# A change to a kernel

A Trainium2 kernel in raw Bass. Each change is traced through the code before it is run; then its result is given, and at the end why.

## The inputs

From the reference program:

~~~python
kernel_name = 'mk_flamingo_gated_d4_seqx_r8_c46f9c'
~~~

The reference program's inputs, by name, type and shape:

~~~text
x: float32 [8, 256, 128]
ctx_1024: float32 [8, 256, 128]
mask_BxS2_ik0: int32 [8, 256]
g_xattn: float32 [4]
g_ffn: float32 [4]
L0_xattn_Wq: float32 [128, 128]
L0_xattn_bq: float32 [128]
L0_xattn_Wk: float32 [128, 128]
L0_xattn_bk: float32 [128]
L0_xattn_Wv: float32 [128, 128]
L0_xattn_bv: float32 [128]
L0_xattn_Wo: float32 [128, 128]
L0_xattn_bo: float32 [128]
L0_ffn_base_w: float32 [128, 128]
L0_ffn_base_b: float32 [128]
L0_ffn_lora_A: float32 [8, 128, 16]
L0_ffn_lora_B: float32 [8, 16, 128]
L0_ffn_router_w: float32 [8, 128]
L0_ffn_router_b: float32 [8]
L1_xattn_Wq: float32 [128, 128]
L1_xattn_Wk: float32 [128, 128]
L1_xattn_Wv: float32 [128, 128]
L1_xattn_bv: float32 [128]
L1_xattn_Wo: float32 [128, 128]
L1_xattn_bo: float32 [128]
L1_ffn_router_w: float32 [64, 128]
L1_ffn_e_bias: float32 [64]
L1_ffn_Wg: float32 [64, 128, 64]
L1_ffn_Wu: float32 [64, 128, 64]
L1_ffn_Wd: float32 [64, 64, 128]
L1_ffn_SWg: float32 [128, 128]
L1_ffn_SWu: float32 [128, 128]
L1_ffn_SWd: float32 [128, 128]
L2_xattn_w_q: float32 [128, 128]
L2_xattn_w_k: float32 [128, 128]
L2_xattn_w_v: float32 [128, 128]
L2_xattn_w_o: float32 [128, 128]
L2_ffn_router_w: float32 [128, 14]
L2_ffn_w1: float32 [14, 128, 256]
L2_ffn_b1: float32 [14, 256]
L2_ffn_w2: float32 [14, 256, 128]
L2_ffn_b2: float32 [14, 128]
L3_xattn_Wq: float32 [128, 128]
L3_xattn_Wk: float32 [128, 128]
L3_xattn_Wv: float32 [128, 128]
L3_xattn_Wo: float32 [128, 128]
L3_xattn_bq: float32 [128]
L3_xattn_bk: float32 [128]
L3_xattn_bv: float32 [128]
L3_xattn_bo: float32 [128]
L3_ffn_q_w: float32 [128, 128]
L3_ffn_q_b: float32 [128]
L3_ffn_k_w: float32 [128, 64]
L3_ffn_k_b: float32 [64]
L3_ffn_v_w: float32 [128, 64]
L3_ffn_v_b: float32 [64]
L3_ffn_o_w: float32 [128, 128]
L3_ffn_o_b: float32 [128]
L3_ffn_router_w: float32 [128, 8]
L3_ffn_router_b: float32 [8]
L3_ffn_w1: float32 [8, 128, 256]
L3_ffn_b1: float32 [8, 256]
L3_ffn_w2: float32 [8, 256, 128]
L3_ffn_b2: float32 [8, 128]
~~~

## The kernel

This version passes the check below. Parts that the changes do not touch are left out, as marked.

~~~python
from contextlib import ExitStack
import concourse.bass as bass
from concourse import mybir
F32 = mybir.dt.float32
F16 = mybir.dt.float16
BF16 = mybir.dt.bfloat16
I32 = mybir.dt.int32
ACT = mybir.ActivationFunctionType
ALU = mybir.AluOpType
AX = mybir.AxisListType
P = 128
B, S, D = 8, 256, 128
T = B * S
NT = T // P
CH = 512
NC = T // CH
H, DH = 16, 8
EPS = 1e-5
BIG = float(2.0 ** 100)
# ... lines 20 to 32 left out
MOE = [
    dict(E=8, J=1, f=ACT.Identity),
    dict(E=64, J=32, f=ACT.Silu),
    dict(E=14, J=28, f=ACT.Gelu),
    dict(E=8, J=16, f=ACT.Gelu),
# ... lines 38 to 42 left out
W_OFF, n = {}, 0
for _l in range(5):
    for _k in "qkvo":
        W_OFF[_k, _l] = n
        n += D
for _k in ("base", "loraA", "loraB"):
    W_OFF[_k] = n
# ... lines 50 to 53 left out
W_N = n
# ... lines 55 to 72 left out
for _k, _w in (("base", D), (("r", 0), 8), (("r", 3), 8), ("ebias", 64), ("g", 8)):
    R_OFF[_k] = n
    n += _w
R_N = n
# ... lines 77 to 85 stand in the diff
        def sb(name, shape, dt=F32):
            return ctx.enter_context(nc.sbuf_tensor(name, shape, dt))
        def sem(name):
# ... lines 89 to 95 stand in the diff
        xh = ao[:].bitcast(F16).rearrange("p (a t) -> p a t", a=2)
        wp = sb("wp", [P, W_N])
        wf = sb("wf", [P, WF])
        cols = sb("cols", [P, C_N])
        rows = sb("rows", [P, R_N])
        b2 = sb("b2", [28, 2, D])
        b2h = sb("b2h", [28, 2, 2, D], F16)
        ident = sb("ident", [P, P])
        identh = sb("identh", [P, P], F16)
        maskq = sb("maskq", [P, 2, 3, P], BF16)
        place = sb("place", [P, 2, P], BF16)
        sel = sb("sel", [P, 2 * T], F16)
        before = sb("before", [P, P], F16)
# ... lines 109 to 115 stand in the diff
        V = sb("V", [P, NT, H, VW])
        stats = sb("stats", [P, NT, 6])
        mom = sb("mom", [P, 6, NT])
        rstd = sb("rstd", [P, NT])
        neghalf = sb("neghalf", [P, NT])
        top = sb("top", [P, NT, 8])
        small = sb("small", [P, 4, NT, 8])
        coefT = sb("coefT", [P, T], F16)
        biasrow = coefT[0:H, :]
        Qs = sb("Qs", [P, 4, 4, S], F16)
        Ks = sb("Ks", [P, 4, 4, S], F16)
# ... lines 127 to 130 left out
        whi = sb("whi", [P, 652], F16)
        work = sb("work", [P, 5248])
        kf = work[:, 0:2048].rearrange("p (k c) -> p k c", k=4)
        parts = work[:, 2048:4096].bitcast(F16).rearrange("p (k a c) -> p k a c", k=4, a=2)
        prob = work[:, 0:4096].rearrange("p (r c) -> p r c", r=8)
        outT = work[:, 4096:5120].rearrange("p (k c) -> p k c", k=2)
        maskf = work[:, 0:1536].rearrange("p (two c m k) -> p two c m k", two=2, c=2, m=3)
        placef = work[:, 1536:2048].rearrange("p (two c k) -> p two c k", two=2, c=2)
        rt = work[:, 0:4096].rearrange("p (r t e) -> p r t e", r=4, t=NT)
        coef = work[:, 4224:5248].bitcast(F16).rearrange("p (t e) -> p t e", t=NT)
        hid = work[:, 0:2048].rearrange("p (r k c) -> p r k c", r=2, k=2)
        hparts = work[:, 2048:4096].bitcast(F16).rearrange("p (r k c) -> p r k c", r=4, k=2)
        yT = work[:, 4096:4608]
# ... lines 144 to 150 stand in the diff
        crows_late = Ks[:].rearrange("p b a t -> p (b a t)").bitcast(F32)[0:64, :].rearrange("p (c k) -> p c k", c=NC)
        weighted_ring = Ks[:].rearrange("p b a t -> p (b a t)").bitcast(F32).rearrange("p (k c) -> p k c", k=4)
# ... lines 153 to 162 stand in the diff
        for l in range(4):
            attention_stage(nc, st, sem, l, dr)
            if l == 3:
                attention_stage(nc, st, sem, 4, dr)
            if l == 2:
                sorted_stage(nc, st, sem, dr)
                continue
            route_stage(nc, st, sem, l, dr)
# ... lines 171 to 180 left out
class StageSemaphores:
    COUNT = 44
# ... lines 183 to 190 left out
    def next_stage(self):
        for s in self.open:
            self.nc.release_semaphore(s)
        last = range(self.first[self.turn], self.first[self.turn] + self.COUNT)
# ... lines 195 to 202 left out
def bc(ap, shape):
    return ap.to_broadcast(shape)
def setup_stage(nc, st, dr, sem):
    ps, x, wp, cols, rows, b2 = (st[k] for k in ("ps", "x", "wp", "cols", "rows", "b2"))
    ao, ctxT, ident, work, xnT = st["ao"], st["ctxT"], st["ident"], st["work"], st["xnT"]
# ... lines 208 to 221 left out
    with nc.Block() as block:
        @block.sync
        def _(sp):
            sp.dma_start(ao[:].rearrange("p (t d) -> p t d", d=D),
                         dr["ctx"].rearrange("b (t p) d -> p (b t) d", p=P)).then_inc(s_ctx, 16)
            sp.dma_start(ident[:], dr["ident"]).then_inc(s_ctx, 16)
            sp.dma_start(maskrow, dr["mask"].rearrange("b (o s) -> o (b s)", o=1)).then_inc(s_keys, 16)
            sp.dma_start(mask16, dr["mask"].rearrange("b (t p) -> (b t) p", p=P)).then_inc(s_keys, 16)
            sp.dma_start(x[:].rearrange("p (t d) -> p t d", d=D),
                         dr["x"].rearrange("b (t p) d -> p (b t) d", p=P)).then_inc(s_x, 16)
            sp.dma_start(work[:, 4224:4352], dr["causal"][:, 1, :]).then_inc(s_strict, 16)
            sp.dma_start(wp[:], dr["wpack"]).then_inc(s_in, 16)
            sp.dma_start(cols[:], dr["cols"]).then_inc(s_in, 16)
            sp.dma_start(rows[:], dr["rows"].partition_broadcast(P)).then_inc(s_in, 16)
            sp.dma_start(b2[:], dr["b2"].rearrange("a e d -> e a d")).then_inc(s_in, 16)
# ... lines 237 to 242 left out
        def _(pe):
# ... lines 244 to 250 left out
            for c in range(NC):
                pe.matmul(ps[:, 4 + c, :], ones, keeprow[:, c * CH:(c + 1) * CH], start=True, stop=True).then_inc(s_spread, 1)
            pe.wait_ge(s_copied, 1)
            pe.transpose(ps[:, 0, 0:NT], keep16, ident[0:16, 0:16]).then_inc(s_q, 1)
            pe.wait_ge(s_copied, 2)
            pe.wait_ge(s_strict, 16)
            pe.transpose(ps[:, 1, 0:P], work[:, 4224:4352], ident[:]).then_inc(s_u, 1)
        @block.gpsimd
        def _(pool):
            pool.memset(krows, -HALF).then_inc(s_krows, 1)
            pool.memset(st["mx"][:], 0.0)
            pool.memset(st["V"][:], 1.0)
            pool.memset(st["zeros"][:], 0.0)
# ... lines 264 to 273 stand in the diff
            pool.wait_ge(s_var, 1)
            pool.tensor_tensor(st["rstd"][:], st["mom"][:, 5, :], st["neghalf"][:], ALU.pow)
        @block.scalar
        def _(act):
            for i in range(4):
                r = slice(32 * i, 32 * i + 32)
                for odd in range(2):
                    act.dma_start(st["maskf"][r, odd], dr["causal"].rearrange(
                        "(c r two) m k -> two r c m k", c=2, two=2)[odd]).then_inc(s_mask, 16)
                    act.dma_start(st["placef"][r, odd], dr["ident"].rearrange(
                        "(c r two) k -> two r c k", c=2, two=2)[odd]).then_inc(s_mask, 16)
            for c in range(NC):
                act.wait_ge(s_t, c + 1)
                act.copy(ctxT[:, c * CH:(c + 1) * CH], ps[:, c, :]).then_inc(s_copied, 1)
# ... lines 288 to 293 left out
        def _(dve):
# ... lines 295 to 297 left out
            dve.memset(st["sel"][0:4, 0:T], HALF).then_inc(s_qrows, 1)
# ... lines 299 to 303 left out
            dve.tensor_copy(st["identh"][:], ident[:])
# ... lines 305 to 308 left out
            dve.tensor_scalar(st["placef"][:, 1], st["placef"][:, 1], float(2.0 ** -40), None,
                              ALU.mult).then_inc(s_scaled, 1)
# ... lines 311 to 321 left out
            dve.tensor_scalar(st["before"][:], ps[:, 1, 0:P], 0.0, None, ALU.is_equal)
            dve.wait_ge(s_in, 64)
            dve.tensor_copy(st["b2h"][:, 0], b2[:])
            dve.drain()
            dve.tensor_tensor(st["b2h"][:, 1], b2[:], st["b2h"][:, 0], ALU.subtract)
# ... lines 327 to 330 left out
def variance(nc, st, dve, at, s_var):
    stats, mom = st["stats"], st["mom"]
# ... lines 333 to 341 left out
    dve.scalar_tensor_tensor(mom[:, 5, at], mom[:, 3, at], 0.25, mom[:, 2, at], ALU.mult, ALU.add).then_inc(s_var, 1)
# ... lines 343 to 349 left out
def inverse_deviation(st, pool, s_var):
    for n, at in enumerate((FIRST_TILES, LAST_TILES)):
        pool.wait_ge(s_var, n + 1)
# ... lines 353 to 367 stand in the diff
    act.copy(st["xnT"][:, c * CH:(c + 1) * CH], st["ps"][:, bank, :]).then_inc(s_xc, 1)
def load_batch(st, queue, b, loaded):
    for dst, src in ((st["Qs"], st["scrQ"]), (st["Ks"], st["scrK"])):
        queue.dma_start(dst[:, b % 4], src[:, :, :, b * S:(b + 1) * S].rearrange("i r a t -> (i r) a t")).then_inc(
            loaded, 16)
def load_experts(nc, st, sp, l, dr):
    for i, k in enumerate(("wg", "wu", "wd") if l == 1 else ("w1", "w2")):
        n = MOE[l]["cols"]
        sp.dma_start(st["wf"][:, i * n:(i + 1) * n], dr[f"L{l}_{k}"]).then_inc(st["wsem"][l], 16)
# ... lines 377 to 380 left out
def ring_places():
    rows_at, turn_at, out_at, place = {}, {}, {}, 0
# ... lines 383 to 395 left out
ROWS_AT, TURN_AT, OUT_AT = ring_places()
STEPS = out_step(3) + 2
PARTS = [("k", 0), ("k", 1), ("q", 0), ("k", 2), ("q", 1), ("k", 3), ("q", 2), ("q", 3)]
def attention_stage(nc, st, sem, a, dr):
# ... lines 400 to 403 left out
    ps, wp, cols, rows, V, kf, parts, biasrow = (
        st[k] for k in ("ps", "wp", "cols", "rows", "V", "kf", "parts", "biasrow"))
    Qs, Ks, prob, ao, outT, rsum, xnT = (st[k] for k in ("Qs", "Ks", "prob", "ao", "outT", "rsum", "xnT"))
    maskq, place, bmax, mx, mxT, ident = (st[k] for k in ("maskq", "place", "bmax", "mx", "mxT", "ident"))
    x, wf, whi, keep = (st[k] for k in ("x", "wf", "whi", "keep"))
# ... lines 409 to 415 left out
    s_xn, s_xt, s_xc, s_var = (sem(f"p{a}_{k}") for k in ("xn", "xt", "xc", "var"))
    projected, high, low, low_masked, kept = (
        sem(f"p{a}_{k}") for k in ("projected", "high", "low", "low_masked", "kept"))
    written = [sem(f"p{a}_written{k}") for k in range(4)]
# ... lines 420 to 430 left out
    layer, first_unit, cut, origin = SPLIT[a]
# ... lines 432 to 449 left out
    with nc.Block() as block:
        @block.tensor
        def _(pe):
            def project(p):
                kind, c = PARTS[p]
# ... lines 455 to 480 left out
            def row_piece(n, i, j):
                slot, at, r = where(n, i)
                bank = 2 * (ROWS_AT[n] % 2) + i
                M, q, k = ps[:, bank, :], Qs[r, slot, at, :], Ks[r, slot, at, :]
# ... lines 485 to 488 left out
                else:
                    c = j - 2
                    kind = maskq[r, c, 0:2, 64 * c:128] if causal == "strict" else \
# ... lines 492 to 496 left out
            def score_piece(m, i, j):
                slot, at, r = where(m, i)
                bank = 4 + (2 * m + i) % 3
                M, q, k = ps[:, bank, :], Qs[r, slot, at, :], Ks[r, slot, at, :]
# ... lines 501 to 504 left out
                else:
                    c = j - 2
                    to = blocks(bank)[:, 0:3:2, 64 * c:64 * c + 64]
                    at = place[r, c:c + 1, 64 * c:64 * c + 64]
# ... lines 509 to 521 left out
            def values(k):
                b, at = k // 4, k % 4
# ... lines 524 to 535 left out
            def turn_sums(u):
# ... lines 537 to 539 left out
                for c in range(4):
                    at = 256 * (c % 2) + 128 * (c // 2)
# ... lines 542 to 746 left out
        def _(pool):
# ... lines 748 to 753 left out
            wparts = wf[:].bitcast(F16).rearrange("p (c two) -> p two c", two=2)
            for u in range(NUNIT):
# ... lines 756 to 770 left out
                at = slice(origin + cut * (u - first_unit),
                           min(origin + cut * (u - first_unit + 1), MOE[layer]["mats"] * MOE[layer]["cols"]))
                part = whi[:, 0:at.stop - at.start]
# ... lines 774 to 782 left out
        def _(sp):
            def write(p):
                kind, c = PARTS[p]
                scr, groups = {"k": (st["scrK"], (0, 2, 1)), "q": (st["scrQ"], (0, 1, 2))}[kind]
                tokens = slice(c * CH, (c + 1) * CH)
                for n, g in enumerate(groups):
# ... lines 789 to 792 left out
                    sp.dma_start(scr[:, 8 * g:8 * g + 8, :, tokens].rearrange("i d a t -> (d a) i t"),
                                 parts[:, p % 4, n // 2, :]).then_inc(written[p % 4], 16)
            def load(b):
                for kind in "kq":
                    p = PARTS.index((kind, b // 2))
                    sp.wait_ge(written[p % 4], 48 * (p // 4 + 1))
# ... lines 799 to 815 left out
            def maxima(u):
                sp.wait_ge(max_turned, u + 1)
                b, half = u // 2, u % 2
                rows_of = Qs[25:128:32, b % 4, 2 * half:2 * half + 2, :].rearrange("i a (c b r) -> i b (a c) r", c=2, b=4)
                for k in range(4):
                    sp.dma_start(rows_of[:, k], mxT[32 * k:32 * k + 4, u % 2]).then_inc(max_in[u % 2], 16)
            for n in range(NPAIR + 2):
# ... lines 823 to 829 stand in the diff
                if n >= 19 and n % 8 == 3 and (n - 19) // 8 + 4 < B:
                    b = (n - 19) // 8 + 4
                    for i in range(2):
                        sp.wait_ge(scored[i], 8 * (b - 3))
# ... lines 834 to 837 left out
def route_stage(nc, st, sem, l, dr):
    ended = sem.next_stage()
    ps, xnT, wp, rows, rt, top, small, coef = (
        st[k] for k in ("ps", "xnT", "wp", "rows", "rt", "top", "small", "coef"))
    E = MOE[l]["E"]
    own = l == 3
    s_xn, s_xt, s_xc = (sem(f"r{l}_{k}") for k in ("xn", "xt", "xc"))
    s_l, s_d, s_a, s_c, s_t = (sem(f"r{l}_{k}") for k in ("logits", "shifted", "exps", "coefs", "turned"))
    lg = ps[:, 0:2, :].rearrange("p b c -> p (b c)")[:, 0:NT * E].rearrange("p (t e) -> p t e", e=E)
    A, Bf, Cf, Df = (rt[:, i, :, 0:E] for i in range(4))
# ... lines 848 to 851 left out
    crows = st["crows"] if l == 1 else st["crows_late"]
    def wide(v, e=E):
        return bc(v.rearrange("p (t o) -> p t o", o=1), [P, NT, e])
    with nc.Block() as block:
        @block.sync
        def _(sp):
            if l >= 1:
                for c in range(NC):
                    sp.wait_ge(s_copied, c + 1)
                    sp.dma_start(st["scrC"][0:E, c * CH:(c + 1) * CH], crows[0:E, c, :]).then_inc(st["s_coef"], 16)
        @block.tensor
        def _(pe):
# ... lines 864 to 866 left out
            for t in range(NT):
                if not own and t % 4 == 0:
                    pe.wait_ge(s_xc, t // 4 + 1)
# ... lines 870 to 918 left out
        def _(dve):
# ... lines 920 to 970 left out
            else:
# ... lines 972 to 980 left out
                dve.tensor_tensor(Bf, A, wide(top[:, :, 0]), ALU.subtract).then_inc(s_d, 1)
# ... lines 982 to 995 left out
            if l != 2:
# ... lines 997 to 1006 left out
                dve.tensor_tensor(Bf, Bf, wide(s1), ALU.mult)
# ... lines 1008 to 1013 left out
            dve.tensor_tensor(coef[:, :, E:2 * E], Bf, coef[:, :, 0:E], ALU.subtract).then_inc(s_c, 1)
def sorted_stage(nc, st, sem, dr):
    ended = sem.next_stage()
# ... lines 1017 to 1030 stand in the diff
        return work[:, at:at + n]
# ... lines 1032 to 1097 stand in the diff
                    pe.wait_ge(second, j // 4 + 1)
                if j >= 3:
                    pe.wait_ge(acted, 2 * (j - 2))
                for b in range(2):
                    for i, (wpart, xpart) in enumerate(PRODUCTS):
                        ins = pe.matmul(ps[:, HB + j % 3, b * P:(b + 1) * P],
                                        wparts[:, wpart, bass.ds(expert[j] + b * P, P)],
# ... lines 1105 to 1123 stand in the diff
            for j in range(TILES + LAGT):
                if j % 4 == 1 and j // 4 + 1 < GROUPS:
                    turn_sorted(j // 4 + 1)
                if j < TILES:
                    do_up(j)
                if j >= LAGT:
                    do_down(j - LAGT)
        @block.scalar
# ... lines 1132 to 1151 stand in the diff
                    first_parts(j // 4 + 1)
                act.wait_ge(up, j + 1)
                if j >= 3:
                    act.wait_ge(split, j - 2)
# ... lines 1156 to 1198 stand in the diff
            dve.tensor_tensor(t1, t1, M, ALU.mult)
            dve.drain()
# ... lines 1201 to 1212 stand in the diff
            dve.wait_ge(exps, 1)
            dve.tensor_reduce(total, Bx, AX.X, ALU.add)
            dve.drain()
# ... lines 1216 to 1227 stand in the diff
                    second_parts(j // 4 + 1)
                dve.wait_ge(acted, 2 * j + 2)
                if j >= 3:
                    dve.wait_ge(down, j - 2)
                dve.tensor_copy(hparts[:, j % 3, 0, :], h32[:, j % 3, :])
                dve.drain()
# ... lines 1234 to 1278 stand in the diff
    E = MOE[0]["E"]
    up, acted, weighed, down = (sem(f"e0_{k}") for k in ("up", "copied", "weighed", "down"))
    s_var = sem("e0_var")
    GB, CB, YB = 0, 2, 4
    g = st["gate"][:, 4:5]
    base, down_w, up_w = (wp[:, W_OFF[k]:W_OFF[k] + D] for k in ("base", "loraB", "loraA"))
    with nc.Block() as block:
# ... lines 1286 to 1290 left out
        def _(pe):
# ... lines 1292 to 1301 left out
            for c in range(NC):
# ... lines 1303 to 1311 left out
                ins.then_inc(down, 1)
        @block.scalar
        def _(act):
            for c in range(NC):
# ... lines 1316 to 1318 left out
                act.copy(hid[:, c % 2, 0, :], ps[:, GB + c % 2, :]).then_inc(acted, 1)
        @block.vector
        def _(dve):
            x3 = x[:].rearrange("p (t d) -> p t d", d=D)
            bias = st["rows"][:, R_OFF["base"]:R_OFF["base"] + D].rearrange("p (o d) -> p o d", o=1)
            dve.scalar_tensor_tensor(x3, bc(bias, [P, NT, D]), g, x3, ALU.mult, ALU.add)
            def weigh(c):
                dve.wait_ge(acted, c + 1)
                if c >= 2:
                    dve.wait_ge(down, c - 1)
                dve.tensor_tensor(hid[:, c % 2, 1, :], hid[:, c % 2, 0, :], ps[:, CB + c % 2, :],
                                  ALU.mult).then_inc(weighed, 1)
            def add(c):
# ... lines 1332 to 1342 left out
def expert_stage(nc, st, sem, l):
    ended = sem.next_stage()
    ps, x, xn, xh, wf, cols, hid, hparts, yT, sel, coefT, b2h = (
        st[k] for k in ("ps", "x", "xn", "xh", "wf", "cols", "hid", "hparts", "yT", "sel", "coefT", "b2h"))
    m_ = MOE[l]
    E, f, N, per = m_["E"], m_["f"], m_["blocks"], 1 if l == 1 else 2
# ... lines 1349 to 1351 left out
    up, acted, weighed, first, second, down = (
        sem(f"e{l}_{k}") for k in ("up", "activated", "weighed", "first_part", "second_part", "down"))
    copied, turned, added, s_var = (sem(f"e{l}_{k}") for k in ("y_copied", "y_turned", "y_added", "var"))
    GB, UB, CB, YB = 0, 2, 4, 6
    cwide, scrC = st["cwide"], st["scrC"]
    ring = st["weighted_ring"]
# ... lines 1358 to 1360 left out
    wparts = wf[:].bitcast(F16).rearrange("p (c two) -> p two c", two=2)
# ... lines 1362 to 1376 left out
    with nc.Block() as block:
# ... lines 1378 to 1459 left out
        def _(act):
# ... lines 1461 to 1467 left out
            def first_part(c, s, r):
                m = N * c
                act.wait_ge(down, s + m)
                act.wait_ge(weighed, s + (m + 2))
                act.copy(hparts[:, (m + r - 1) % 4, 0, :], weighted(m + r - 1)).then_inc(first, 1)
            def copy_output(c):
                if c > 0:
                    act.wait_ge(turned, c)
                act.wait_ge(down, N * (c + 1) + 4)
                act.copy(yT, ps[:, YB + c % 2, :]).then_inc(copied, 1)
            for c in range(NC):
                def step(s, r):
# ... lines 1480 to 1482 left out
                    if c > 0 and r == LAG:
                        copy_output(c - 1)
                steps(c, act, step)
            first_part(NC, 0, 0)
            copy_output(NC - 1)
        @block.vector
# ... lines 1489 to 1495 stand in the diff
                q = E * c + r // 2
                coef = cwide[:, (r - 1) % 4 if gated else q % 4, :]
                dve.wait_ge(acted, s + (m + 1))
# ... lines 1499 to 1502 left out
                if gated and isinstance(s, int) and s == 0:
                    dve.tensor_tensor(h1, h0, ps[:, UB + (m + r) % 2, :], ALU.mult).then_inc(weighed, 1)
# ... lines 1505 to 1510 left out
                dve.tensor_tensor(h1, h0, coef, ALU.mult).then_inc(weighed, 1)
            def add(c):
                dve.wait_ge(turned, c + 1)
                xc = x[:, c * CH:(c + 1) * CH]
                dve.scalar_tensor_tensor(xc, ps[:, YB + c % 2, :], g, xc, ALU.mult, ALU.add).then_inc(added, 1)
# ... lines 1516 to 1523 left out
def kernel(**inputs):
# ... lines 1525 to 1530 left out
    def pad_heads(w):
        return np.concatenate([w.reshape(w.shape[0], H, 4), np.zeros((w.shape[0], H, 4), np.float32)],
                              axis=2).reshape(w.shape[0], H * DH)
# ... lines 1534 to 1565 left out
    sel = np.zeros((P, SEL_N), np.float16)
    for l in range(4):
        E = MOE[l]["E"]
# ... lines 1569 to 1580 left out
    def down(w2):
        return w2.transpose(1, 0, 2).reshape(P, -1)
    b2 = np.zeros((2, 28, D), np.float32)
# ... lines 1584 to 1598 left out
    dr = {k: nc.dram_tensor(f"in_{k}", v.shape, mybir.dt.from_np(v.dtype), kind="ExternalInput").ap()
# ... lines 1600 to 1604 left out
~~~

## The check

Each version is built for the chip and then run in the instruction-level simulator with its race detector on. The run must end, and the outputs must be finite and agree with the reference within bounds. A version can fail by a data race, a semaphore race, a deadlock, NaN or inf, wrong values, a read of memory that it has not written, or a refusal by the build. The simulator fills memory that was never written with NaN and refuses most reads of bytes that still belong to an earlier tile.

## Change 1, to the kernel above

~~~diff
--- before.py
+++ after.py
@@ -77,9 +77,11 @@
 SEL_OFF = {0: 0, 1: 128, 2: 128 + 32 * 128, 3: 128 + 32 * 128 + 14 * 128}
 SEL_N = 128 * (1 + 32 + 14 + 8)
 WF = 3 * 33 * 128
+XW = D + 1
 TILES = NT + 13
 SLOTS = TILES * P
 GROUPS = (TILES + 3) // 4
+PAIRS = (TILES + 1) // 2
 SPLIT = {0: (1, 7, 528, 0), 1: (1, 0, 495, 9 * 528), 2: (2, 5, 652, 0), 3: (3, 8, 256, 0), 4: (3, 0, 128, 8 * 256)}
 def build(nc, dr, out):
     with ExitStack() as ctx:
@@ -89,7 +91,7 @@
             return ctx.enter_context(nc.semaphore(name))
         ps = ctx.enter_context(nc.psum_tensor("ps", [P, 8, CH], F32))
         x = sb("x", [P, NT * D])
-        xn = sb("xn", [P, NT * D])
+        xn = sb("xn", [P, NT * XW])
         xnT = sb("xnT", [P, T])
         ctxT = sb("ctxT", [P, T])
         ao = sb("ao", [P, T])
@@ -109,7 +111,7 @@
         ones16 = sb("ones16", [P, P], F16)
         count = sb("count", [P, 32])
         tri = sb("tri", [P, 14, 14])
-        zeros = sb("zeros", [P, P])
+        zeros = sb("zeros", [P, XW])
         keep = sb("keep", [P, T], BF16)
         qkeep = sb("qkeep", [P, NT])
         gate = sb("gate", [P, 8])
@@ -144,7 +146,7 @@
         scrQ = nc.dram_tensor("scrQ", [4, 32, 4, T], F16, kind="Internal").ap()
         scrK = nc.dram_tensor("scrK", [4, 32, 4, T], F16, kind="Internal").ap()
         scrC = nc.dram_tensor("scrC", [64, T], F32, kind="Internal").ap()
-        crows = xn[0:64, :].rearrange("p (c k) -> p c k", c=NC)
+        crows = xn[0:64, 0:T].rearrange("p (c k) -> p c k", c=NC)
         cwide = Qs[:].rearrange("p b a t -> p (b a t)").bitcast(F32).rearrange("p (k c) -> p k c", k=4)
         wsem = [sem(f"experts_loaded{l}") for l in range(4)]
         s_coef = sem("coefs_written")
@@ -153,10 +155,10 @@
         s_out = sem("s_out")
         s_const = sem("fixed_rows_written")
         s_zero = sem("slots_zeroed")
-        s_scattered = sem("rows_scattered")
-        s_gathered = [sem(f"rows_gathered{c}") for c in range(NC)]
-        scrX = nc.dram_tensor("scrX", [SLOTS, D], F32, kind="Internal").ap()
-        scrY = nc.dram_tensor("scrY", [SLOTS, D], F32, kind="Internal").ap()
+        s_scattered = [sem(f"rows_scattered{k}") for k in range(2)]
+        s_returned = [sem(f"rows_returned{k}") for k in range(4)]
+        scrX = nc.dram_tensor("scrX", [SLOTS, XW], F32, kind="Internal").ap()
+        scrO = nc.dram_tensor("scrO", [T + 1, D], F32, kind="Internal").ap()
         st = dict(locals())
         sem = StageSemaphores(nc)
         setup_stage(nc, st, dr, sem)
@@ -264,10 +266,10 @@
             pool.memset(st["ones16"][:], 1.0)
             pool.memset(st["tri"][:], 0.0)
             for j in range(TILES):
-                pool.memset(st["count"][:, j:j + 1], float(j))
+                pool.memset(st["count"][:, j:j + 1], float(P * j))
             pool.drain()
-            for e in range(14):
-                pool.memset(st["tri"][:, e, 0:e + 1], 1.0)
+            for e in range(1, 14):
+                pool.memset(st["tri"][:, e, 0:e], float(P))
             pool.wait_ge(s_mask, 256)
             pool.wait_ge(s_scaled, 1)
             pool.tensor_tensor(st["place"][:], st["placef"][:, 0], st["placef"][:, 1], ALU.add)
@@ -353,15 +355,14 @@
         pool.tensor_tensor(st["rstd"][:, at], st["mom"][:, 5, at], st["neghalf"][:, at], ALU.pow)
 def apply_norm(st, dve, c, s_xn):
     for t in range(4 * c, 4 * c + 4):
-        tile = slice(t * D, (t + 1) * D)
-        ins = dve.tensor_scalar(st["xn"][:, tile], st["x"][:, tile], st["mom"][:, 4, t:t + 1],
+        ins = dve.tensor_scalar(st["xn"][:, t * XW:t * XW + D], st["x"][:, t * D:(t + 1) * D], st["mom"][:, 4, t:t + 1],
                                 st["rstd"][:, t:t + 1], ALU.subtract, ALU.mult)
     ins.then_inc(s_xn, 1)
 def turn_normed(st, pe, c, bank, s_xn, s_xt):
     pe.wait_ge(s_xn, c + 1)
     for k in range(4):
         t = 4 * c + k
-        ins = pe.transpose(st["ps"][:, bank, k * P:(k + 1) * P], st["xn"][:, t * D:(t + 1) * D], st["ident"][:])
+        ins = pe.transpose(st["ps"][:, bank, k * P:(k + 1) * P], st["xn"][:, t * XW:t * XW + D], st["ident"][:])
     ins.then_inc(s_xt, 1)
 def copy_normed(st, act, c, bank, s_xt, s_xc):
     act.wait_ge(s_xt, c + 1)
@@ -823,7 +824,7 @@
                 if a == 0 and n == 56:
                     sp.dma_start(st["sel"][:, 0:P], dr["sel"][:, 0:P]).then_inc(st["wsem"][0], 16)
                     sp.dma_start(st["scrX"].rearrange("(j p) d -> p j d", p=P),
-                                 st["zeros"][:].rearrange("p (o d) -> p o d", o=1).to_broadcast([P, TILES, D])).then_inc(
+                                 st["zeros"][:].rearrange("p (o d) -> p o d", o=1).to_broadcast([P, TILES, XW])).then_inc(
                                      st["s_zero"], 16)
                 if n >= 6 and n % 4 == 2:
                     maxima((n - 6) // 4)
@@ -1017,14 +1018,16 @@
     l, E, N = 2, 14, 28
     ps, x, xn, xnT, wp, cols, work, top, small = (
         st[k] for k in ("ps", "x", "xn", "xnT", "wp", "cols", "work", "top", "small"))
-    sel, Qs, Ks, scrX, scrY = (st[k] for k in ("sel", "Qs", "Ks", "scrX", "scrY"))
+    sel, Qs, Ks, scrX, scrO, coefT, b2h = (st[k] for k in ("sel", "Qs", "Ks", "scrX", "scrO", "coefT", "b2h"))
     s_xn, s_xt, s_xc, s_var = (sem(f"m_{k}") for k in ("xn", "xt", "xc", "var"))
     logits, picked, ranked, placed, numbered = (
         sem(f"m_{k}") for k in ("logits", "picked", "ranked", "placed", "numbered"))
-    shifted, exps, b2_in, b2_split = (sem(f"m_{k}") for k in ("shifted", "exps", "b2_loaded", "b2_split"))
-    scattered, gathered = st["s_scattered"], st["s_gathered"]
-    written = [sem(f"m_written{k}") for k in range(2)]
+    shifted, exps = (sem(f"m_{k}") for k in ("shifted", "exps"))
+    chosen_turned, chosen_copied, b2_made, b2_added = (
+        sem(f"m_{k}") for k in ("chosen_turned", "chosen_copied", "b2_made", "b2_added"))
+    scattered, returned = st["s_scattered"], st["s_returned"]
     sorted_in = [sem(f"m_sorted_in{g}") for g in range(GROUPS)]
+    back_in = [sem(f"m_back_in{c}") for c in range(NC)]
     turned, first, second = (sem(f"m_{k}") for k in ("sorted_turned", "sorted_first", "sorted_second"))
     up, acted, split, down, copied = (sem(f"m_{k}") for k in ("up", "activated", "hidden_split", "down", "y_copied"))
     def part(at, n):
@@ -1032,66 +1035,86 @@
     A, Bx, Dm, t1 = (part(at, NT * E).rearrange("p (t e) -> p t e", e=E) for at in (0, 256, 512, 768))
     cmp = part(1024, E * 16).rearrange("p (e k) -> p e k", k=16)
     trit = part(1280, E * E).rearrange("p (e k) -> p e k", k=E)
-    cmp2 = work[0:1, 1536:1536 + TILES * E].rearrange("p (j e) -> p j e", e=E)
+    cmp2 = work[0:1, 1536:1536 + TILES * (E - 1)].rearrange("p (j e) -> p j e", e=E - 1)
     h32 = part(2048, 768).rearrange("p (r c) -> p r c", r=3)
     hparts = part(2816, 768).bitcast(F16).rearrange("p (r k c) -> p r k c", r=3, k=2)
     M = part(3584, 112).bitcast(F16).rearrange("p (t e) -> p t e", e=E)
-    share, tiles, ends, start = (part(at, E) for at in (3712, 3728, 3744, 3760))
+    tiles, start = (part(at, E) for at in (3712, 3728))
     posf, total, coefg = (part(at, NT) for at in (3776, 3824, 3808))
     pos = part(3792, NT).bitcast(mybir.dt.uint32)
     owner = work[0:1, 3904:3904 + TILES]
     at256 = work[0:1, 3840:3840 + TILES].bitcast(I32)
     at2 = work[0:1, 3872:3872 + TILES].bitcast(I32)
-    ys = part(4096, 1024).rearrange("p (k c) -> p k c", k=2)
+    ys = part(4096, 1024).rearrange("p (k c) -> p k c", k=4)
     only = small[:, 3, :, :]
     xhi, xlo = (q[:].rearrange("p b a t -> p (b a t)") for q in (Qs, Ks))
-    b2row = Ks[:].rearrange("p b a t -> p (b a t)").bitcast(F32)[0:1, 0:E * D]
-    b2w = sel[0:1, 0:2 * E * D].rearrange("p (e k d) -> p e k d", e=E, k=2)
-    b2flat = sel[0:1, 0:2 * E * D]
-    lg = ps[:, 0, 0:NT * E].rearrange("p (t e) -> p t e", e=E)
+    LB = (0, 2, 3, 4)
+    lg = [ps[:, LB[c], 0:4 * E].rearrange("p (t e) -> p t e", e=E) for c in range(NC)]
     rank = ps[:, 1, 0:(NT + 1) * E].rearrange("p (t e) -> p t e", e=E)
+    chosen = ps[:, 2:4, :].rearrange("p b c -> p (b c)").bitcast(F16)
     wparts = st["wf"][:].bitcast(F16).rearrange("p (c two) -> p two c", two=2)
     PRODUCTS = ((0, 0), (0, 1), (1, 0))
-    LAGT = 2
+    LAGT, SOON = 2, 10
     HB, YB = 2, 5
     g = st["gate"][:, 4 + l:5 + l]
     def in_group(gr):
         return min(4, TILES - 4 * gr)
-    def sorted32(gr):
-        at = (xnT if gr < 4 else st["ao"])[:, gr % 4 * CH:gr % 4 * CH + in_group(gr) * D]
-        return at
+    def sorted_tile(j):
+        buf = (xnT[:], st["ao"][:], sel[:].bitcast(F32))[j // 12]
+        return buf[:, j % 12 * XW:(j % 12 + 1) * XW]
+    def sorted_group(gr):
+        buf = (xnT[:], st["ao"][:], sel[:].bitcast(F32))[gr // 3]
+        return buf[:, gr % 3 * 4 * XW:(gr % 3 * 4 + in_group(gr)) * XW].rearrange("p (k d) -> p k d", d=XW)
+    def in_pair(pr):
+        return min(2, TILES - 2 * pr)
     def wide(v, e):
         return bc(v.rearrange("p (t o) -> p t o", o=1), [P, v.shape[1], e])
     with nc.Block() as block:
         @block.tensor
         def _(pe):
-            for c in range(NC):
-                turn_normed(st, pe, c, 4 + c, s_xn, s_xt)
+            def count_chosen(c):
+                pe.wait_ge(picked, c + 1)
+                pe.matmul(rank[:, 4 * c:4 * c + 4, :], st["before"][:], M[:, 4 * c:4 * c + 4, :], start=False, stop=False)
+                for t in range(4 * c, 4 * c + 4):
+                    ins = pe.matmul(rank[:, t + 1:NT + 1, :], st["ones16"][:], bc(M[:, t:t + 1, :], [P, NT - t, E]),
+                                    start=False, stop=(t == NT - 1))
+                ins.then_inc(ranked, 1)
+            pe.matmul(ps[:, 1, 0:(NT + 1) * E], st["ones16"][:],
+                      st["zeros"][:].bitcast(F16)[:, 0:(NT + 1) * E], start=True, stop=False)
+            turn_normed(st, pe, 0, 4, s_xn, s_xt)
+            for c in range(NC):
+                if c + 1 < NC:
+                    turn_normed(st, pe, c + 1, 5 + c, s_xn, s_xt)
+                pe.wait_ge(s_xc, c + 1)
+                for t in range(4 * c, 4 * c + 4):
+                    ins = pe.matmul(lg[c][:, t - 4 * c, :], xnT[:, t * P:(t + 1) * P], wp[:, W_OFF["r", l]:W_OFF["r", l] + E],
+                                    start=True, stop=True)
+                ins.then_inc(logits, 1)
+                if c > 0:
+                    count_chosen(c - 1)
+            count_chosen(NC - 1)
             for t in range(NT):
-                if t % 4 == 0:
-                    pe.wait_ge(s_xc, t // 4 + 1)
-                ins = pe.matmul(lg[:, t, :], xnT[:, t * P:(t + 1) * P], wp[:, W_OFF["r", l]:W_OFF["r", l] + E],
-                                start=True, stop=True)
-            ins.then_inc(logits, 1)
-            pe.wait_ge(picked, 1)
-            pe.matmul(rank[:, 0:NT, :], st["before"][:], M, start=True, stop=False)
-            pe.matmul(rank[:, NT, :], st["ones16"][:], M[:, 0, :], start=False, stop=False)
-            for t in range(NT):
-                last = NT if t == 0 else NT + 1
-                ins = pe.matmul(rank[:, t + 1:last, :], st["ones16"][:],
-                                bc(M[:, t:t + 1, :], [P, last - t - 1, E]), start=False, stop=(t == NT - 1))
-            ins.then_inc(ranked, 1)
+                ins = pe.transpose(chosen[0:E, t * P:(t + 1) * P], M[:, t, :], st["identh"][:])
+            ins.then_inc(chosen_turned, 1)
             pe.wait_ge(numbered, 1)
             expert = [pe.value_load(at256[:, j:j + 1], min_val=0, max_val=13 * 256) for j in range(TILES)]
+            pe.wait_ge(chosen_copied, 1)
+            for c in range(NC):
+                for t in range(4 * c, 4 * c + 4):
+                    for k in range(2):
+                        ins = pe.matmul(ps[:, 4 + c, t % 4 * P:(t % 4 + 1) * P], coefT[0:E, t * P:(t + 1) * P],
+                                        b2h[0:E, k, 0, :], start=(k == 0), stop=(k == 1))
+                ins.then_inc(b2_made, 1)
+            pe.wait_ge(b2_added, NC)
+            pe.wait_ge(scattered[0], 16 * SOON)
+            for k in range(40):
+                pe.matmul(ps[:, 7, :], st["place"][0:32, 0, :], st["keep"][0:32, 0:CH], start=True, stop=True)
             def turn_sorted(gr):
                 pe.wait_ge(sorted_in[gr], 16)
-                if gr == 0:
-                    pe.wait_ge(placed, 1)
                 if gr >= 2:
                     pe.wait_ge(second, gr - 1)
-                at = sorted32(gr)
                 for k in range(in_group(gr)):
-                    ins = pe.transpose(ps[:, gr % 2, k * P:(k + 1) * P], at[:, k * P:(k + 1) * P], st["ident"][:])
+                    ins = pe.transpose(ps[:, gr % 2, k * P:(k + 1) * P], sorted_tile(4 * gr + k)[:, 0:D], st["ident"][:])
                 ins.then_inc(turned, 1)
             def do_up(j):
                 if j % 4 == 0:
@@ -1105,19 +1128,14 @@
                                         (xhi, xlo)[xpart][:, j * P:(j + 1) * P], start=(i == 0), stop=(i == 2))
                 ins.then_inc(up, 1)
             def do_down(j):
-                if j == 0:
-                    pe.wait_ge(b2_split, 1)
                 pe.wait_ge(split, j + 1)
-                if j % 4 == 0 and j >= 8:
-                    pe.wait_ge(copied, j // 4 - 1)
-                y = ps[:, YB + j // 4 % 2, j % 4 * P:(j % 4 + 1) * P]
-                for k in range(2):
-                    pe.matmul(y, st["ones16"][0:1, :], b2flat[:, bass.ds(expert[j] + k * D, D)], start=(k == 0),
-                              stop=False)
+                if j % 2 == 0 and j >= 6:
+                    pe.wait_ge(copied, j // 2 - 2)
+                y = ps[:, YB + j // 2 % 3, j % 2 * P:(j % 2 + 1) * P]
                 for b in range(2):
                     for i, (wpart, hpart) in enumerate(PRODUCTS):
                         ins = pe.matmul(y, hparts[:, j % 3, hpart, b * P:(b + 1) * P],
-                                        wparts[:, wpart, bass.ds(expert[j] + (N * P + b * P), P)], start=False,
+                                        wparts[:, wpart, bass.ds(expert[j] + (N * P + b * P), P)], start=(b == 0 and i == 0),
                                         stop=(b == 1 and i == 2))
                 ins.then_inc(down, 1)
             turn_sorted(0)
@@ -1132,20 +1150,22 @@
         def _(act):
             for c in range(NC):
                 copy_normed(st, act, c, 4 + c, s_xt, s_xc)
-            act.wait_ge(shifted, 1)
+            act.wait_ge(shifted, NC)
             act.activation(Bx, Bx, ACT.Exp).then_inc(exps, 1)
+            act.wait_ge(chosen_turned, 1)
+            act.copy(coefT[0:E, :], chosen[0:E, :]).then_inc(chosen_copied, 1)
             act.wait_ge(numbered, 1)
             bias_at = [act.value_load(at2[:, j:j + 1], min_val=0, max_val=26) for j in range(TILES)]
             def first_parts(gr):
                 act.wait_ge(turned, gr + 1)
                 n = in_group(gr) * P
                 act.copy(xhi[:, gr * CH:gr * CH + n], ps[:, gr % 2, 0:n]).then_inc(first, 1)
-            def copy_output(gr):
-                act.wait_ge(down, min(4 * gr + 4, TILES))
-                if gr >= 2:
-                    act.wait_ge(written[gr % 2], 16 * (gr // 2))
-                n = in_group(gr) * P
-                act.copy(ys[:, gr % 2, 0:n], ps[:, YB + gr % 2, 0:n]).then_inc(copied, 1)
+            def copy_output(pr):
+                act.wait_ge(down, min(2 * pr + 2, TILES))
+                if pr >= 4:
+                    act.wait_ge(returned[pr % 4], 32 * (pr // 4))
+                n = in_pair(pr) * P
+                act.copy(ys[:, pr % 4, 0:n], ps[:, YB + pr % 3, 0:n]).then_inc(copied, 1)
             first_parts(0)
             for j in range(TILES):
                 if j % 4 == 1 and j // 4 + 1 < GROUPS:
@@ -1156,43 +1176,43 @@
                 for b in range(2):
                     act.activation(h32[:, j % 3, b * P:(b + 1) * P], ps[:, HB + j % 3, b * P:(b + 1) * P], ACT.Gelu,
                                    bias=cols[:, bass.ds(bias_at[j] + (C_OFF["b1", 2] + b), 1)]).then_inc(acted, 1)
-                if j % 4 == 3 and j >= 7:
-                    copy_output(j // 4 - 1)
-            copy_output(GROUPS - 2)
-            copy_output(GROUPS - 1)
+                if j % 2 == 0 and j >= 4:
+                    copy_output((j - 4) // 2)
+            for pr in range((TILES - 5) // 2 + 1, PAIRS):
+                copy_output(pr)
         @block.vector
         def _(dve):
-            for c in range(NC):
-                apply_norm(st, dve, c, s_xn)
+            def choose(c):
+                at = slice(4 * c, 4 * c + 4)
+                dve.wait_ge(logits, c + 1)
+                dve.tensor_copy(A[:, at], lg[c])
+                dve.drain()
+                for t in range(4 * c, 4 * c + 4):
+                    dve.max(top[:, t, :], A[:, t, :])
+                dve.drain()
+                dve.tensor_copy(only[:, at, 0], top[:, at, 0])
+                dve.tensor_tensor(Bx[:, at], A[:, at], wide(top[:, at, 0], E), ALU.subtract).then_inc(shifted, 1)
+                dve.drain()
+                for t in range(4 * c, 4 * c + 4):
+                    dve.match_replace(Dm[:, t, :], only[:, t, :], A[:, t, :], -BIG)
+                dve.drain()
+                dve.tensor_scalar(M[:, at], Dm[:, at], -BIG / 2, None, ALU.is_le).then_inc(picked, 1)
+            apply_norm(st, dve, 0, s_xn)
             dve.memset(only, BIG)
-            dve.wait_ge(logits, 1)
-            dve.tensor_copy(A, lg)
-            dve.drain()
-            for t in range(NT):
-                dve.max(top[:, t, :], A[:, t, :])
-            dve.drain()
-            dve.tensor_copy(only[:, :, 0], top[:, :, 0])
-            dve.tensor_tensor(Bx, A, wide(top[:, :, 0], E), ALU.subtract).then_inc(shifted, 1)
-            dve.drain()
-            for t in range(NT):
-                dve.match_replace(Dm[:, t, :], only[:, t, :], A[:, t, :], -BIG)
-            dve.drain()
-            dve.tensor_scalar(M, Dm, -BIG / 2, None, ALU.is_le).then_inc(picked, 1)
-            dve.wait_ge(ranked, 1)
-            dve.tensor_scalar(share, rank[:, NT, :], 1.0 / P, None, ALU.mult)
-            dve.drain()
-            dve.tensor_tensor(cmp, bc(share.rearrange("p (e o) -> p e o", o=1), [P, E, 16]),
+            apply_norm(st, dve, 1, s_xn)
+            for c in range(NC):
+                if c + 2 < NC:
+                    apply_norm(st, dve, c + 2, s_xn)
+                choose(c)
+            dve.wait_ge(ranked, NC)
+            dve.tensor_tensor(cmp, bc(rank[:, NT, :].rearrange("p (e o) -> p e o", o=1), [P, E, 16]),
                               bc(st["count"][:, 0:16].rearrange("p (o k) -> p o k", o=1), [P, E, 16]), ALU.is_gt)
             dve.drain()
             dve.tensor_reduce(tiles, cmp, AX.X, ALU.add)
             dve.drain()
             dve.tensor_tensor(trit, st["tri"][:], bc(tiles.rearrange("p (o k) -> p o k", o=1), [P, E, E]), ALU.mult)
             dve.drain()
-            dve.tensor_reduce(ends, trit, AX.X, ALU.add)
-            dve.drain()
-            dve.tensor_tensor(start, ends, tiles, ALU.subtract)
-            dve.drain()
-            dve.tensor_scalar(start, start, float(P), None, ALU.mult)
+            dve.tensor_reduce(start, trit, AX.X, ALU.add)
             dve.drain()
             dve.tensor_tensor(t1, rank[:, 0:NT, :], bc(start.rearrange("p (o e) -> p o e", o=1), [P, NT, E]), ALU.add)
             dve.drain()
@@ -1201,12 +1221,10 @@
             dve.tensor_reduce(posf, t1, AX.X, ALU.add)
             dve.drain()
             dve.tensor_copy(pos, posf).then_inc(placed, 1)
-            dve.tensor_tensor(cmp2, bc(ends[0:1].rearrange("p (o e) -> p o e", o=1), [1, TILES, E]),
-                              bc(st["count"][0:1, 0:TILES].rearrange("p (j o) -> p j o", o=1), [1, TILES, E]), ALU.is_le)
+            dve.tensor_tensor(cmp2, bc(start[0:1, 1:E].rearrange("p (o e) -> p o e", o=1), [1, TILES, E - 1]),
+                              bc(st["count"][0:1, 0:TILES].rearrange("p (j o) -> p j o", o=1), [1, TILES, E - 1]), ALU.is_le)
             dve.drain()
             dve.tensor_reduce(owner, cmp2, AX.X, ALU.add)
-            dve.drain()
-            dve.tensor_scalar(owner, owner, 13.0, None, ALU.min)
             dve.drain()
             dve.tensor_scalar(at256, owner, 256.0, None, ALU.mult)
             dve.tensor_scalar(at2, owner, 2.0, None, ALU.mult).then_inc(numbered, 1)
@@ -1216,12 +1234,19 @@
             dve.reciprocal(coefg, total)
             dve.drain()
             dve.tensor_scalar(coefg, coefg, g, None, ALU.mult)
+            dve.drain()
+            for c in range(NC):
+                dve.wait_ge(b2_made, c + 1)
+                for t in range(4 * c, 4 * c + 4):
+                    xt = x[:, t * D:(t + 1) * D]
+                    ins = dve.scalar_tensor_tensor(xt, ps[:, 4 + c, t % 4 * P:(t % 4 + 1) * P], coefg[:, t:t + 1], xt,
+                                                   ALU.mult, ALU.add)
+                ins.then_inc(b2_added, 1)
             def second_parts(gr):
                 dve.wait_ge(first, gr + 1)
                 n = in_group(gr) * P
                 dve.tensor_tensor(xlo[:, gr * CH:gr * CH + n], ps[:, gr % 2, 0:n], xhi[:, gr * CH:gr * CH + n],
                                   ALU.subtract).then_inc(second, 1)
-            dve.wait_ge(b2_split, 1)
             second_parts(0)
             for j in range(TILES):
                 if j % 4 == 1 and j // 4 + 1 < GROUPS:
@@ -1234,45 +1259,43 @@
                 dve.tensor_tensor(hparts[:, j % 3, 1, :], h32[:, j % 3, :], hparts[:, j % 3, 0, :],
                                   ALU.subtract).then_inc(split, 1)
             for c in range(NC):
-                dve.wait_ge(gathered[c], 64)
+                dve.wait_ge(back_in[c], 16)
                 for t in range(4 * c, 4 * c + 4):
-                    tile = slice(t * D, (t + 1) * D)
-                    dve.scalar_tensor_tensor(x[:, tile], xn[:, tile], coefg[:, t:t + 1], x[:, tile], ALU.mult, ALU.add)
+                    xt = x[:, t * D:(t + 1) * D]
+                    dve.scalar_tensor_tensor(xt, xn[:, t * XW:t * XW + D], coefg[:, t:t + 1], xt, ALU.mult, ALU.add)
                 added_chunk(nc, st, dve, c, s_var)
         @block.gpsimd
         def _(pool):
             pool.sem_clear(ended)
-            pool.wait_ge(b2_in, 16)
-            row = b2row.rearrange("p (e d) -> p e d", e=E)
-            pool.tensor_copy(b2w[:, :, 0, :], row)
+            pool.iota(xn[:].bitcast(I32).rearrange("p (t w) -> p t w", w=XW)[:, :, D], [[P, NT]], base=1,
+                      channel_multiplier=1)
             pool.drain()
-            pool.tensor_tensor(b2w[:, :, 1, :], row, b2w[:, :, 0, :], ALU.subtract).then_inc(b2_split, 1)
             pool.wait_ge(st["s_zero"], 16)
             pool.wait_ge(placed, 1)
             for t in range(NT):
                 pool.indirect_dma_start(scrX, bass.IndirectOffsetOnAxis(ap=pos[:, t:t + 1], axis=0),
-                                        xn[:, t * D:(t + 1) * D], None).then_inc(scattered, 16)
-            for k in range(2):
-                pool.wait_ge(written[k], 16 * ((GROUPS + 1 - k) // 2))
-            for t in range(NT):
-                pool.indirect_dma_start(xn[:, t * D:(t + 1) * D], None, scrY,
-                                        bass.IndirectOffsetOnAxis(ap=pos[:, t:t + 1], axis=0)).then_inc(gathered[t // 4], 16)
+                                        xn[:, t * XW:(t + 1) * XW], None).then_inc(scattered[t >= SOON], 16)
+            for j in range(TILES):
+                pr = j // 2
+                if j % 2 == 0:
+                    pool.wait_ge(copied, pr + 1)
+                slot = sorted_tile(j)[:, D:XW].bitcast(mybir.dt.uint32)
+                pool.indirect_dma_start(scrO, bass.IndirectOffsetOnAxis(ap=slot, axis=0),
+                                        ys[:, pr % 4, j % 2 * P:(j % 2 + 1) * P], None).then_inc(returned[pr % 4], 16)
             inverse_deviation(st, pool, s_var)
         @block.sync
         def _(sp):
-            sp.dma_start(b2row.rearrange("p (e d) -> p e d", e=E),
-                         dr["b2"][0:1, 0:E, :]).then_inc(b2_in, 16)
-            sp.wait_ge(scattered, 16 * NT)
+            sp.wait_ge(scattered[0], 16 * SOON)
+            sp.wait_ge(scattered[1], 16 * (NT - SOON))
             for gr in range(GROUPS):
                 n = in_group(gr)
-                sp.dma_start(sorted32(gr).rearrange("p (k d) -> p k d", d=D),
-                             scrX[4 * gr * P:(4 * gr + n) * P, :].rearrange("(k p) d -> p k d", p=P)).then_inc(
-                                 sorted_in[gr], 16)
-            for gr in range(GROUPS):
-                n = in_group(gr)
-                sp.wait_ge(copied, gr + 1)
-                sp.dma_start(scrY[4 * gr * P:(4 * gr + n) * P, :].rearrange("(k p) d -> p k d", p=P),
-                             ys[:, gr % 2, 0:n * P].rearrange("p (k d) -> p k d", d=D)).then_inc(written[gr % 2], 16)
+                sp.dma_start(sorted_group(gr), scrX[4 * gr * P:(4 * gr + n) * P, :].rearrange("(k p) d -> p k d", p=P)).then_inc(
+                    sorted_in[gr], 16)
+            for k in range(4):
+                sp.wait_ge(returned[k], 16 * sum(in_pair(pr) for pr in range(k, PAIRS, 4)))
+            for c in range(NC):
+                sp.dma_start(xn[:].rearrange("p (t w) -> p t w", w=XW)[:, 4 * c:4 * c + 4, 0:D],
+                             scrO[1 + c * CH:1 + (c + 1) * CH, :].rearrange("(t p) d -> p t d", p=P)).then_inc(back_in[c], 16)
 def adapter_stage(nc, st, sem):
     ended = sem.next_stage()
     ps, x, xnT, wp, hid, sel, coefT = (st[k] for k in ("ps", "x", "xnT", "wp", "hid", "sel", "coefT"))
@@ -1489,7 +1512,8 @@
         def _(dve):
             dve.sem_inc(weighed, 2)
             if l == 3:
-                dve.scalar_tensor_tensor(x[:], xn[:], g, x[:], ALU.mult, ALU.add)
+                x3, xn3 = (v.rearrange("p (t d) -> p t d", t=NT)[:, :, 0:D] for v in (x[:], xn[:]))
+                dve.scalar_tensor_tensor(x3, xn3, g, x3, ALU.mult, ALU.add)
             def weigh(c, s, r):
                 m = N * c
                 h0, h1 = act_out(m + r), weighted(m + r)
~~~

### Trace

1. Hunks in order.
- Constants: XW=129 and PAIRS=15 are added. With NT=16, TILES=29 and GROUPS=8.
- `xn` becomes [P,2064] and `zeros` [P,129]. `crows` takes columns 0:T.
- `s_scattered` has 2 entries and `s_returned` 4. `scrX` is [3712,129]; `scrO` [2049,128] replaces `scrY`.
- `count` holds 128j. `tri` is strict and holds 128.
- The norm helpers step by XW, and the zeroing DMA is 129 wide.
- Sorted stage: new views, banks `LB=(0,2,3,4)`, chunked routing, a b2 product in banks 4..7, warm matmuls in bank 7, pairs in banks 5..7, scatter into `scrO`, reload into `xn`.
- Expert stage, l==3: strided views of `x` and `xn`.

2. Space. `xn` grows by 64 bytes and `zeros` by 4. The total cannot be formed from the printed lines. Stage semaphores are 4+5+2+4+(8+4)+3+5=35, below COUNT=44. The global ones for the scatter and the return go from 5 to 6.

3. Does every `xn` user know the new pitch? `apply_norm`, `turn_normed`, `crows`, the scatter, the reload and the l==3 add all do. `x3, xn3` split 2048/16=128 and 2064/16=129, and both cut to 128. Route and attention bodies are left out, so any writer there stays unjudged.

4. Rank bank. The first matmul writes `ps[:, 1, 0:238]` with `start=True` from 238 of the 258 F16 elements of `zeros`, which setup memsets. Every later `rank` matmul in bank 1 has `start=False`. Could another start clear bank 1's bits? `lg` uses banks 0,2,3,4 and the norm transposes use 4..7. The Trainium skill's page on PSUM says a start clears bits only in its own bank. For t=0 the sum goes to rank[1:17], 16 tiles, matching `NT - t`; for t=15 it goes to rank[16]. rank[16] is the total.

5. Bank handover. `lg[3]` sits in bank 4, which ACT read for chunk 0; `s_xc` >= 4 precedes it. `chosen` covers banks 2 and 3 (2048 F16 = 4096 bytes). It follows `picked` >= 4, and DVE drains its `lg` copies before that increment. The b2 matmuls reuse 4..7 after all `s_xc` and all `picked`. Bank 1 is rewritten by `turn_sorted(1)` after `numbered`, behind the drained `t1` read. Banks 2,3 go to `up` after `chosen_copied`. Each handover has a wait.

6. DVE chunks. `choose(c)` waits `logits` c+1 and touches A, Bx, Dm and M in that chunk only. `only` is memset before; `dve.drain()` separates it from the column write. ACT waits `shifted` = 4 before the in-place Exp.

7. Numbering. `cmp` compares the count with 128k, k 0..15; the sum is ceil(cnt/128), and 2048 gives 16. It has one PSUM operand and one SBUF operand. `tri[e,0:e]=128` makes `start[e]` 128 times the earlier tiles. `owner` counts e=1..13 with start[e] <= 128j, at most 13, so the removed min is not needed and 13*256 meets `max_val`. Empty experts are stepped over correctly. Tile sum <= 16+13=29. `cmp2` is 377 long and ends at 1913.

8. b2. `b2h[:,0]` is the high part and `[:,1]` the low; the second index is the layer, and index 0 is the layer the old `dr["b2"][0:1...]` loaded. The transpose output is F16 like M and `identh`. `coefT[0:14]` is written before `chosen_copied`. Each region has start at k=0 and stop at k=1. `coefg` is drained before use. x gains coefg*b2 and later coefg*y, the same sum as before.

9. Warm matmuls: bank 7, after `b2_added` >= 4, so DVE has read it. `place` is written in setup. Who writes `keep` rows 0:32, columns 0:512? Those lines are left out. The bank 7 result is never read, because pair 2 starts with `start=True`.

10. Index column. `iota` gives 1+128t+p into column 128 as I32; DVE writes columns 0:128, so the bytes are disjoint. It drains before the scatter, which waits `s_zero` and `placed`. Ten DMAs give scattered[0]=160 and six give scattered[1]=96; both waits are for the totals.

11. Sorted buffers. Twelve tiles use 1548 of 2048 floats in `xnT` and `ao`; tiles 24..28 use 645 of the 2048 floats in `sel`. Groups 6 and 7 start at 0 and 516, matching `sorted_tile`. The previous readers of `xnT` are behind `placed`. Could `sel` hold data needed later? The old stage already overwrote its row 0 columns 0:3584, so a preloaded layer-3 selection would already have been damaged there.

12. Pair ring. `do_down(6)` waits copied 1 for bank 5; `do_down(28)` waits copied 12, and pair 11 was the last user of that bank (14%3=2, 11%3=2). ACT copies pair 0 at j=4, pair 12 at j=28, then 13 and 14. Pair 4 waits returned[0] 32, two DMAs of pair 0; pair 12 waits 96. No later DMA can fill these waits, since it follows the next `copied`. PE at j=8 needs copied 1, issued after activation 4: no cycle.

13. Return. Totals are pairs 8,8,7,6 = 29 DMAs, and `in_pair(14)`=1 agrees. Pool reads the slot column after `copied` pr+1, which descends from `sorted_in` through PE, so it is landed. Every token row 1..2048 is written once before SP reloads. Old `xn` readers, the scatters, were waited on by SP.

14. Padding slots. Their index is the zero bits from `zeros`, so all target `scrO` row 0. Several in-flight DMAs, and several partitions of one, can write row 0 with nothing ordering them. The skill's page on DMA says duplicate indices leave one writer's data and that DMAs on one queue are not ordered. Is the value used? The reload begins at `scrO[1 + c * CH`, so row 0 is never read and values are safe. Whether the detector sees these dynamic rows is not shown; this is a write-write overlap in the literal sense. The base kernel already keeps sixteen indirect writes to `scrX` in flight, though to distinct rows, so tensor-wide overlap alone is evidently accepted.

15. Weighing. No value error, missing wait or cycle was found. The riskiest new access is the repeated write of `scrO` row 0. Its consequence is closed by the reload from row 1, though its detection as a race is not. Next come the unseen writers of `keep` and `xn`. The forecast is a pass, with a data race as the main alternative.

Verdict before the run: it passes the check (chance of passing: 66 in 100).

### Result

The version failed with a data race.

~~~text
RaceCondition: Single-core race (core 0)
WRITE(scrO) without proper synchronization with prior op WRITE(scrO) that updates rows_returned0 to 32, but this WRITE only waited on rows_returned0 >= 0. Both are SDMA packets (numbered per (queue, engine) ring, over the whole run, in the order their producers registered them): prior is packets on SWDGE queue 0 (qPoolDynamic) engines 6,7,8,9,10,11,12,13,14,15 (#17 on engine 0); current is packets on SWDGE queue 0 (qPoolDynamic) engines 7,8,9,10,11,12,13,14,15 (#19 on engine 0): the two DMAs spray these bytes over their engines differently (or the simulator does not know which engine moves whi [cut]
Prior Instruction I-14988 :  PL DMACopy out=[dt.float32@scrO_set:[[128, 2049], [1, 128]]] in=[dt.float32@work_set+4224:[[5248, 128], [1, 128]], dt.uint32@xnT_set+257:[[2048, 128], [1, 1]], R[Pool_last_index_14986]] queue=qPoolDynamic mode=Copy oob_is_err=True cce_op=AluOpType.bypass single_packet=False ant_dge_precooked=False  update:S[rows_returned0]+=16
Current Instruction I-14995 :  PL DMACopy out=[dt.float32@scrO_set:[[128, 2049], [1, 128]]] in=[dt.float32@work_set+4480:[[5248, 128], [1, 128]], dt.uint32@xnT_set+515:[[2048, 128], [1, 1]], R[Pool_last_index_14993]] queue=qPoolDynamic mode=Copy oob_is_err=True cce_op=AluOpType.bypass single_packet=False ant_dge_precooked=False  update:S[rows_returned1]+=16
~~~

## Trying a fix

Step 14 found this fault. The prior write is tile 1 (`ys` column 4224, slot 257) and the current one tile 3 (4480, slot 515). Both likely hold padding, so both write `scrO` row 0, spread over engines differently, and `rows_returned0` 32 is unwaited. Each padding slot needs its own row.

~~~diff
--- before.py
+++ after.py
@@ -159,5 +159,5 @@
         s_returned = [sem(f"rows_returned{k}") for k in range(4)]
         scrX = nc.dram_tensor("scrX", [SLOTS, XW], F32, kind="Internal").ap()
-        scrO = nc.dram_tensor("scrO", [T + 1, D], F32, kind="Internal").ap()
+        scrO = nc.dram_tensor("scrO", [SLOTS + T, D], F32, kind="Internal").ap()
         st = dict(locals())
         sem = StageSemaphores(nc)
@@ -1023,5 +1023,5 @@
     logits, picked, ranked, placed, numbered = (
         sem(f"m_{k}") for k in ("logits", "picked", "ranked", "placed", "numbered"))
-    shifted, exps = (sem(f"m_{k}") for k in ("shifted", "exps"))
+    shifted, exps, filled = (sem(f"m_{k}") for k in ("shifted", "exps", "filled"))
     chosen_turned, chosen_copied, b2_made, b2_added = (
         sem(f"m_{k}") for k in ("chosen_turned", "chosen_copied", "b2_made", "b2_added"))
@@ -1047,4 +1047,5 @@
     at2 = work[0:1, 3872:3872 + TILES].bitcast(I32)
     ys = part(4096, 1024).rearrange("p (k c) -> p k c", k=4)
+    dest = part(1920, TILES).bitcast(I32)
     only = small[:, 3, :, :]
     xhi, xlo = (q[:].rearrange("p b a t -> p (b a t)") for q in (Qs, Ks))
@@ -1246,4 +1247,7 @@
                 dve.wait_ge(first, gr + 1)
                 n = in_group(gr) * P
+                dve.wait_ge(filled, 1)
+                for j in range(4 * gr, 4 * gr + in_group(gr)):
+                    dve.tensor_tensor(dest[:, j:j + 1], dest[:, j:j + 1], sorted_tile(j)[:, D:XW].bitcast(I32), ALU.max)
                 dve.tensor_tensor(xlo[:, gr * CH:gr * CH + n], ps[:, gr % 2, 0:n], xhi[:, gr * CH:gr * CH + n],
                                   ALU.subtract).then_inc(second, 1)
@@ -1268,5 +1272,6 @@
         def _(pool):
             pool.sem_clear(ended)
-            pool.iota(xn[:].bitcast(I32).rearrange("p (t w) -> p t w", w=XW)[:, :, D], [[P, NT]], base=1,
+            pool.iota(dest, [[P, TILES]], base=0, channel_multiplier=1).then_inc(filled, 1)
+            pool.iota(xn[:].bitcast(I32).rearrange("p (t w) -> p t w", w=XW)[:, :, D], [[P, NT]], base=SLOTS,
                       channel_multiplier=1)
             pool.drain()
@@ -1280,5 +1285,5 @@
                 if j % 2 == 0:
                     pool.wait_ge(copied, pr + 1)
-                slot = sorted_tile(j)[:, D:XW].bitcast(mybir.dt.uint32)
+                slot = dest[:, j:j + 1].bitcast(mybir.dt.uint32)
                 pool.indirect_dma_start(scrO, bass.IndirectOffsetOnAxis(ap=slot, axis=0),
                                         ys[:, pr % 4, j % 2 * P:(j % 2 + 1) * P], None).then_inc(returned[pr % 4], 16)
@@ -1296,5 +1301,5 @@
             for c in range(NC):
                 sp.dma_start(xn[:].rearrange("p (t w) -> p t w", w=XW)[:, 4 * c:4 * c + 4, 0:D],
-                             scrO[1 + c * CH:1 + (c + 1) * CH, :].rearrange("(t p) d -> p t d", p=P)).then_inc(back_in[c], 16)
+                             scrO[SLOTS + c * CH:SLOTS + (c + 1) * CH, :].rearrange("(t p) d -> p t d", p=P)).then_inc(back_in[c], 16)
 def adapter_stage(nc, st, sem):
     ended = sem.next_stage()
~~~

Padding writes rows 0 to 3711 by slot and tokens write 3712 to 5759, so no row repeats. The maximum finishes before `split`, from which `copied` descends. `dest` takes `work` columns 1920 to 1948, after `cmp2` ends at 1913; stage semaphores reach 36 of 44. The int32 maximum is new, though its values are exact in fp32. A fault hidden behind the first, in the return or layer 3, weighs most. Chance of passing: 75 in 100.

The patched version passed the check.

The pass confirms the cause: with a row per slot, no two return writes share bytes, within a DMA or between DMAs. The patch cures the fault, adding no wait between the returns and keeping their overlap. It gives up `scrO`'s small size (2049 rows become 5760) and adds 29 maxima and a `filled` wait on DVE. No hunk was tested alone, and the patched version was not run on a chip.

## Why change 1 failed

The rule comes from the check, which fails a version for a data race: two unordered writes to the same DRAM bytes are one, whether or not the bytes are read. The Trainium skill's page on DMA agrees that one queue does not order its DMAs.

Before the change, `scrY` was written by plain DMAs over separate slot ranges, so padding slots had rows of their own. The scatter to `scrX` used distinct `pos` rows.

On a chip only the checker's objection remains: the reload begins at `scrO[1 + c * CH`, after all `returned` totals, so row 0 is never read. Chip run: not run.

The trace in hindsight. Step 14 found the overlap, then set "row 0 is never read and values are safe" against it. It left open whether the detector sees dynamic rows, and step 15 still forecast a pass. The check fails a version for a data race and states no exemption for bytes that are never read. Its own comparison pointed the other way: the sixteen in-flight writes to `scrX` go to distinct rows, and the padding returns do not.

`pool.wait_ge(copied, pr + 1)` reaches back through `returned` only from pair 4 on, and then only to pairs at least four earlier; nearer pairs are unordered.

Step 15's "No value error, missing wait or cycle was found" sits badly with step 14. The counts recheck: 35 stage semaphores, 377 elements of `cmp2`, and 8, 8, 7, 6 return DMAs. The patched version passed, so the unprinted writers of `keep` and `xn` that the trace worried about hid no fault that the check finds.

To carry over. When an indirect scatter sends all padding entries to one dump row, check whether two such DMAs can be in flight: the race check counts that shared row even if nothing reads it. Distinct dump rows, or a wait on the earlier DMA's semaphore between the two, cures this. A wait orders only separate DMAs; it cannot order writes to a row that is repeated within one DMA.
